# A change to a kernel

A Trainium2 kernel in Tile for eight cores. Each change is traced through the code before it is run; then its result is given, and at the end why.

## The inputs

From the reference program:

~~~python
kernel_name = 'mk_xattn_ffn_d1_seqx_r2_9a55a3'
~~~

The reference program's inputs, by name, type and shape, before any split over the cores:

~~~text
x: bfloat16 [2, 2048, 512]
ctx_1024: bfloat16 [2, 77, 512]
L0_xattn_Wq: bfloat16 [512, 512]
L0_xattn_bq: bfloat16 [512]
L0_xattn_Wk: bfloat16 [512, 512]
L0_xattn_bk: bfloat16 [512]
L0_xattn_Wv: bfloat16 [512, 512]
L0_xattn_bv: bfloat16 [512]
L0_xattn_Wo: bfloat16 [512, 512]
L0_xattn_bo: bfloat16 [512]
L0_ffn_Wg: bfloat16 [512, 2048]
L0_ffn_bg: bfloat16 [2048]
L0_ffn_Wu: bfloat16 [512, 2048]
L0_ffn_bu: bfloat16 [2048]
L0_ffn_Wd: bfloat16 [2048, 512]
L0_ffn_bd: bfloat16 [512]
L0_ffn_Wq: bfloat16 [512, 512]
L0_ffn_keys: bfloat16 [4, 64, 2, 64]
L0_ffn_down_embed: bfloat16 [2048, 512]
L0_ffn_up_embed: bfloat16 [2048, 512]
~~~

## The kernel

This version passes the check below.

~~~python
from contextlib import ExitStack
import concourse.bass as bass
from concourse import mybir
BF = mybir.dt.bfloat16
F32 = mybir.dt.float32
I32 = mybir.dt.int32
U32 = mybir.dt.uint32
ALU = mybir.AluOpType
ACTF = mybir.ActivationFunctionType
AX = mybir.AxisListType
H = 16
E = 32
S = 77
D = 512
NT = 4
SCALE = E ** -0.5
def input_shard_spec():
    return {
        "x": ("core_a", ("core_b", "hbm"), None),
        "ctx_1024": ("core_a", None, None),
    }
def kernel(tc, ins, outs):
    nc = tc.nc
    out = outs[0]
    pe, dve, act, pool, sp = nc.tensor, nc.vector, nc.scalar, nc.gpsimd, nc.sync
    with ExitStack() as st:
        cst = st.enter_context(tc.tile_pool(name="cst", bufs=1))
        wk = st.enter_context(tc.tile_pool(name="wk", bufs=2))
        mid = st.enter_context(tc.tile_pool(name="mid", bufs=1))
        est = ExitStack()
        ear = est.enter_context(tc.tile_pool(name="ear", bufs=1))
        ps2 = st.enter_context(tc.tile_pool(name="ps2", bufs=2, space=bass.MemoryType.PSUM))
        ps1 = st.enter_context(tc.tile_pool(name="ps1", bufs=4, space=bass.MemoryType.PSUM))
        def w2():
            return ps2.tile([128, 2, 512], F32, name="w2", tag="w2")
        def w1(dt=F32):
            return ps1.tile([128, 512 if dt == F32 else 1024], dt, name="w1", tag="w1")
        x_sb = ear.tile([128, NT, D], BF, name="x_sb")
        for T in range(NT):
            sp.dma_start(out=x_sb[:, T, :], in_=ins["x"][0, T * 128:T * 128 + 128, :])
        ctx_sb = ear.tile([S, D], BF, name="ctx_sb")
        act.dma_start(out=ctx_sb[:], in_=ins["ctx_1024"][0, :, :])
        act.preload_act_table_set("natural_log_exp_and_others")
        def load_w(eng, key, kc, n, name, pool_=cst, parts=1):
            t = pool_.tile([128, kc, n], BF, name=name)
            src = ins[key][:, :].rearrange("(c p) n -> p c n", p=128)
            m = n // parts
            for i in range(parts):
                eng.dma_start(out=t[:, :, i * m:i * m + m], in_=src[:, :, i * m:i * m + m])
            return t
        def load_t(key, n, name, pool_=ear):
            t = pool_.tile([128, 4, n], BF, name=name)
            sp.dma_start(out=t[:], in_=ins[key][:, :], transpose=True)
            return t
        wqT = load_t("L0_xattn_Wq", D, "wqT")
        wkT = load_t("L0_xattn_Wk", D, "wkT")
        wvT = load_t("L0_xattn_Wv", D, "wvT")
        wfT = load_t("L0_ffn_Wq", D, "wfT")
        woT = load_t("L0_xattn_Wo", D, "woT")
        wg = load_w(sp, "L0_ffn_Wg", 4, 2048, "wg", parts=2)
        wu = load_w(sp, "L0_ffn_Wu", 4, 2048, "wu", parts=2)
        dnT = load_t("L0_ffn_down_embed", 2048, "dnT", cst)
        wd = load_w(sp, "L0_ffn_Wd", 16, D, "wd")
        up = load_w(sp, "L0_ffn_up_embed", 16, D, "up")
        ones = ear.tile([128, 512], BF, name="ones")
        dve.memset(ones[:], 1.0)
        ident = cst.tile([128, 128], BF, name="ident")
        dve.memset(ident[:], 1.0)
        pool.affine_select(out=ident[:], in_=ident[:], pattern=[[-1, 128]], compare_op=ALU.is_equal,
                           fill=0.0, base=0, channel_multiplier=1)
        kbd = ear.tile([128, 4, 4, S], BF, name="kbd")
        dve.memset(kbd[:], 0.0)
        eps = cst.tile([128, 1], F32, name="eps")
        dve.memset(eps[:], 1e-5)
        bias_n = ear.tile([36, 128], BF, name="bias_n")
        for key, o, n in (("L0_xattn_bq", 0, 4), ("L0_ffn_bg", 4, 16), ("L0_ffn_bu", 20, 16)):
            pool.dma_start(out=bias_n[o:o + n, :], in_=ins[key][:].rearrange("(c p) -> c p", p=128))
        keys_n = ear.tile([64, 2, 4, 64], BF, name="keys_n")
        for p in range(2):
            pool.dma_start(out=keys_n[:, p], in_=ins["L0_ffn_keys"][:, :, p, :].rearrange("h k n -> k h n"))
        gbd = ear.tile([128, 4, 128], BF, name="gbd")
        pool.memset(gbd[:], 0.0)
        rows = ear.tile([128, 3, D], BF, name="rows")
        pool.memset(rows[:], 0.0)
        e0 = ear.tile([128, 128], BF, name="e0")
        dve.memset(e0[:], 0.0)
        dve.memset(e0[0:1, :], 1.0)
        for i, key in enumerate(("L0_xattn_bk", "L0_xattn_bv", "L0_xattn_bo")):
            pool.dma_start(out=rows[0:1, i, :], in_=ins[key][:].unsqueeze(0))
        nm = ear.tile([128, NT, 4, 32], BF, name="nm")
        pool.memset(nm[:], 0.0)
        sel = ear.tile([128, 4, 4, S], BF, name="sel")
        pool.memset(sel[:], 1.0)
        pool.affine_select(out=sel[:], in_=sel[:], pattern=[[-32, 4], [-1, 4], [0, S]],
                           compare_op=ALU.is_equal, fill=0.0, base=0, channel_multiplier=1)
        bd_b = ear.tile([128, D], BF, name="bd_b")
        pool.dma_start(out=bd_b[:], in_=ins["L0_ffn_bd"][:].partition_broadcast(128))
        iota_f = wk.tile([128, 128], F32, name="iota_f", bufs=1)
        pool.iota(iota_f[:], pattern=[[1, 128]], base=0, channel_multiplier=0, allow_small_or_imprecise_dtypes=True)
        iota_b = cst.tile([128, 128], BF, name="iota_b")
        pool.tensor_copy(iota_b[:], iota_f[:])
        x1 = cst.tile([128, NT, D], F32, name="x1")
        xn = ear.tile([128, NT, D], BF, name="xn")
        xnT = ear.tile([128, 4, 512], BF, name="xnT")
        hT = cst.tile([128, 4, 512], BF, name="hT")
        hb = ear.tile([128, NT, D], BF, name="hb")
        ctxT = ear.tile([128, 4, S], BF, name="ctxT")
        qT = ear.tile([128, 4, 512], BF, name="qT")
        vv = ear.tile([S, D], BF, name="vv")
        G = cst.tile([128, 4, 512], BF, name="G")
        bias = cst.tile([128, 36], F32, name="bias")
        vc, ac_ = dve.tensor_copy, act.copy
        state = {}
        def stats(src, key):
            stt = wk.tile([128, 6], F32, name="bn6")
            dve.bn_stats(stt[:], src)
            mv = wk.tile([128, 2], F32, name="bn2", bufs=4)
            dve.bn_aggr(mv[:], stt[:])
            state[key] = mv
        def rstd(key):
            mv = state[key]
            rs = wk.tile([128, 1], F32, name="rstd", bufs=4)
            act.activation(rs[:], mv[:, 1:2], ACTF.Ln, bias=eps[:], scale=1.0)
            act.activation(rs[:], rs[:], ACTF.Exp, scale=-0.5)
            state[key] = mv, rs
        def norm(src, dst, key):
            mv, rs = state[key]
            dve.tensor_scalar(dst, src, mv[:, 0:1], rs[:], op0=ALU.subtract, op1=ALU.mult)
        def tr(src, key):
            pt = w1(BF)
            for dc in range(4):
                pe.transpose(pt[:, dc * 128:dc * 128 + 128], src[:, dc * 128:dc * 128 + 128], ident[:])
            state[key] = pt
        def tr_copy(dst, key, copy=None):
            (copy or ac_)(dst, state[key][:, 0:512].rearrange("p (c t) -> p c t", c=4))
        def queries(hf, oc, eng):
            pq = w1()
            c0 = hf * 256
            for dc in range(4):
                pe.matmul(pq[:, 0:256], wqT[:, dc, oc * 128:oc * 128 + 128], xnT[:, dc, c0:c0 + 256], start=dc == 0, stop=dc == 3)
            o = qT[:, oc, c0:c0 + 256]
            if eng is act:
                act.activation(o, pq[:, 0:256], ACTF.Identity, bias=bias[:, oc:oc + 1], scale=1.0)
            else:
                dve.tensor_scalar(o, pq[:, 0:256], bias[:, oc:oc + 1], None, op0=ALU.add)
        def queries2(o2):
            pq = w2()
            for j in range(2):
                oc = 2 * o2 + j
                for dc in range(4):
                    pe.matmul(pq[:, j, 0:256], wqT[:, dc, oc * 128:oc * 128 + 128], xnT[:, dc, 256:512], start=dc == 0, stop=dc == 3)
            for j in range(2):
                oc = 2 * o2 + j
                act.activation(qT[:, oc, 256:512], pq[:, j, 0:256], ACTF.Identity, bias=bias[:, oc:oc + 1], scale=1.0)
        def keys():
            pkv = [w1()[:, 0:2 * S].rearrange("p (c s) -> p c s", c=2) for _ in range(2)]
            for oc in range(4):
                o = pkv[oc // 2][:, oc % 2, :]
                for dc in range(4):
                    pe.matmul(o, wkT[:, dc, oc * 128:oc * 128 + 128], ctxT[:, dc, :], start=dc == 0, stop=False)
                pe.matmul(o, rows[:, 0, oc * 128:oc * 128 + 128], e0[:, 0:S], start=False, stop=True)
            for j in range(2):
                for g in range(4):
                    (ac_, vc)[j](kbd[32 * g:32 * g + 32, 2 * j:2 * j + 2, g, :], pkv[j][32 * g:32 * g + 32])
        def warm(n):
            pw = w1()
            for _ in range(n):
                pe.matmul(pw[:], ones[:, 0:128], ones[:], start=True, stop=True)
        def values():
            pv = w1()
            for dc in range(4):
                pe.matmul(pv[0:S, :], ctxT[:, dc, :], wvT[:, dc, :], start=dc == 0, stop=False)
            pe.matmul(pv[0:S, :], e0[:, 0:S], rows[:, 1, :], start=False, stop=True)
            ac_(vv[:], pv[0:S, :])
        def row_max(T, ocs=range(4)):
            for oc in ocs:
                pm = w1()
                pe.matmul(pm[:, 0:4 * S], qT[:, oc, T * 128:T * 128 + 128], kbd[:, oc, :, :], start=True, stop=True)
                dve.tensor_reduce(nm[:, T, :, oc], pm[:, 0:4 * S].rearrange("p (g s) -> p g s", g=4),
                                  axis=AX.X, op=ALU.max, negate=True)
        def max_t(hf):
            pn = w1(BF)
            for i in range(2):
                pe.transpose(pn[:, i * 128:i * 128 + 128], nm[:, 2 * hf + i].rearrange("p g o -> p (g o)"), ident[:])
            nmT = ear.tile([128, 256], BF, name="nmT", bufs=2)
            dve.tensor_copy(nmT[:], pn[:, 0:256])
            PT = ear.tile([S, H, 256], BF, name="PT", bufs=2)
            atT = ear.tile([128, 4, 256], BF, name="atT", bufs=2)
            state["h", hf] = nmT, PT, atT
        def probs(hf, oc):
            nmT, PT, _ = state["h", hf]
            c0 = hf * 256
            pp = w2()
            ppv = pp[0:S].rearrange("p j (a t) -> p (j a) t", a=2)
            for g in range(4):
                pe.matmul(ppv[:, g, :], kbd[:, oc, g, :], qT[:, oc, c0:c0 + 256], start=True, stop=False)
                pe.matmul(ppv[:, g, :], sel[:, g, oc, :], nmT[:], start=False, stop=True)
            act.activation(PT[:, 4 * oc:4 * oc + 4, :], ppv, ACTF.Exp, scale=SCALE)
        def attend(hf, o2):
            _, PT, atT = state["h", hf]
            if hf:
                po = w2()
                pa, pz = po[:, 0, :], po[:, 1, :]
            else:
                pa, pz = w1()[:], w1()[:]
            for oc in (2 * o2, 2 * o2 + 1):
                c = (oc % 2) * 256
                for k in range(2):
                    for g in range(4):
                        h = 4 * oc + g
                        pe.matmul((pa, pz)[k][32 * g:32 * g + 32, c:c + 256], ones[0:S, 0:32] if k else vv[:, h * 32:h * 32 + 32],
                                  PT[:, h, :], start=True, stop=True, tile_position=(0, 32 * g))
            state["at", hf, o2] = pa, pz
        def inv(hf, o2):
            pa, pz = state["at", hf, o2]
            rs = wk.tile([128, 512], F32, name="rs")
            act.activation(rs[:], pz, ACTF.Ln)
            act.activation(rs[:], rs[:], ACTF.Exp, scale=-1.0)
            state["at", hf, o2] = pa, rs
        def scale(hf, o2):
            pa, rs = state["at", hf, o2]
            atT = state["h", hf][2]
            dve.tensor_tensor(atT[:, 2 * o2:2 * o2 + 2, :].rearrange("p c t -> p (c t)"), pa, rs[:], op=ALU.mult)
        def project(T, n=0):
            atT = state["h", T // 2][2]
            px = w1()
            for _ in range(n):
                pe.matmul(px[:], ones[:, 0:128], ones[:], start=True, stop=True)
            pe.matmul(px[:], ident[:], x_sb[:, T, :], start=True, stop=False)
            pe.matmul(px[:], e0[:], rows[:, 2, :], start=False, stop=False)
            for oc in range(4):
                pe.matmul(px[:], atT[:, oc, (T % 2) * 128:(T % 2) * 128 + 128], woT[:, oc, :], start=False, stop=oc == 3)
            state["px", T] = px[:]
        def fold_keys():
            pkk = w1(BF)
            for p in range(2):
                for hp in range(2):
                    c = p * 2 + hp
                    pe.transpose(pkk[:, c * 64:c * 64 + 64], keys_n[:, p, 2 * hp:2 * hp + 2, :].rearrange("k h n -> k (h n)"),
                                 ident[0:64, 0:64])
            for j in range(2):
                ac_(gbd[64 * j:64 * j + 64, :, 64 * j:64 * j + 64],
                    pkk[64 * j:64 * j + 64, 0:256].rearrange("p (c k) -> p c k", c=4))
        def fold(dc, copy):
            pg = w1()
            for c in range(4):
                pe.matmul(pg[:, c * 128:c * 128 + 128], wfT[:, c, dc * 128:dc * 128 + 128], gbd[:, c, :],
                          start=True, stop=True)
            copy(G[:, dc, :], pg[:])
        xT_ = lambda T: xnT[:, :, T * 128:T * 128 + 128]
        hT_ = lambda T: hT[:, :, T * 128:T * 128 + 128]
        def simil(T):
            psim = w1()
            for dc in range(4):
                pe.matmul(psim[:], hT[:, dc, T * 128:T * 128 + 128], G[:, dc, :], start=dc == 0, stop=dc == 3)
            sim = mid.tile([128, 512], F32, name="sim", bufs=NT)
            ac_(sim[:], psim[:])
            return sim
        pmlp = {}
        def mlp_mm(f, *halves):
            if f not in pmlp:
                if f % 2:
                    pmlp[f] = w1()[:], w1()[:]
                else:
                    pp = w2()
                    pmlp[f] = pp[:, 0, :], pp[:, 1, :]
            c0, n = (halves[0] * 256, 256 * len(halves))
            for j, w in enumerate((wg, wu)):
                for dc in range(4):
                    pe.matmul(pmlp[f][j][:, c0:c0 + n], w[:, dc, f * 128:f * 128 + 128], hT[:, dc, c0:c0 + n],
                              start=dc == 0, stop=dc == 3)
        px_ = lambda T: state["px", T]
        with tc.manual_schedule(engines={mybir.EngineType.PE, mybir.EngineType.Activation, mybir.EngineType.DVE}):
            warm(5)
            pt = w1(BF)
            for dc in range(4):
                pe.transpose(pt[:, dc * 128:dc * 128 + S], ctx_sb[:, dc * 128:dc * 128 + 128], ident[0:S, 0:S])
            ac_(ctxT[:], pt[:, 0:512].rearrange("p (c t) -> p c t", c=4)[:, :, 0:S])
            warm(4)
            for T in range(2):
                stats(x_sb[:, T, :], T + 10)
                rstd(T + 10)
            norm(x_sb[:, 0, :], xn[:, 0, :], 10)
            tr(xn[:, 0, :], 10)
            warm(2)
            stats(x_sb[:, 2, :], 12)
            tr_copy(xT_(0), 10)
            norm(x_sb[:, 1, :], xn[:, 1, :], 11)
            tr(xn[:, 1, :], 11)
            rstd(12)
            tr_copy(xT_(1), 11)
            bias_p = w1(BF)
            pe.transpose(bias_p[:, 0:36], bias_n[:], ident[0:36, 0:36])
            warm(2)
            ac_(bias[:], bias_p[:, 0:36])
            stats(x_sb[:, 3, :], 13)
            rstd(13)
            queries(0, 0, act)
            norm(x_sb[:, 2, :], xn[:, 2, :], 12)
            norm(x_sb[:, 3, :], xn[:, 3, :], 13)
            queries(0, 1, dve)
            tr(xn[:, 2, :], 12)
            queries(0, 2, act)
            tr(xn[:, 3, :], 13)
            queries(0, 3, dve)
            keys()
            tr_copy(xT_(2), 12)
            tr_copy(xT_(3), 13)
            row_max(0)
            queries2(0)
            row_max(1, (0, 1))
            values()
            row_max(1, (2, 3))
            queries2(1)
            fold_keys()
            max_t(0)
            fold(0, ac_)
            fold(1, ac_)
            probs(0, 0)
            row_max(2)
            probs(0, 1)
            row_max(3)
            probs(0, 2)
            probs(0, 3)
            attend(0, 0)
            inv(0, 0)
            max_t(1)
            attend(0, 1)
            inv(0, 1)
            scale(0, 0)
            scale(0, 1)
            probs(1, 0)
            probs(1, 1)
            project(0)
            project(1)
            stats(px_(0), 0)
            rstd(0)
            stats(px_(1), 1)
            rstd(1)
            probs(1, 2)
            probs(1, 3)
            norm(px_(0), hb[:, 0, :], 0)
            tr(hb[:, 0, :], 20)
            norm(px_(1), hb[:, 1, :], 1)
            tr(hb[:, 1, :], 21)
            vc(x1[:, 0, :], px_(0))
            vc(x1[:, 1, :], px_(1))
            tr_copy(hT_(0), 20, vc)
            tr_copy(hT_(1), 21, vc)
            fold(2, vc)
            fold(3, vc)
            attend(1, 0)
            inv(1, 0)
            attend(1, 1)
            inv(1, 1)
            sims = [simil(0), simil(1)]
            scale(1, 0)
            scale(1, 1)
            project(2)
            project(3)
            stats(px_(2), 2)
            rstd(2)
            norm(px_(2), hb[:, 2, :], 2)
            mlp_mm(0, 0)
            tr(hb[:, 2, :], 22)
            stats(px_(3), 3)
            rstd(3)
            norm(px_(3), hb[:, 3, :], 3)
            tr_copy(hT_(2), 22, vc)
            mlp_mm(1, 0)
            tr(hb[:, 3, :], 23)
            tr_copy(hT_(3), 23, vc)
            ac_(x1[:, 2, :], px_(2))
            ac_(x1[:, 3, :], px_(3))
        for T in range(NT):
            pool.tensor_tensor(x1[:, T, :], x1[:, T, :], bd_b[:], op=ALU.add)
        est.close()
        lat = st.enter_context(tc.tile_pool(name="lat", bufs=1, reuse_waits="tile"))
        Rt = []
        for i in range(2):
            r = lat.tile([128, 32, 4, 16], BF, name=f"R{i}")
            pool.memset(r[:], 0.0)
            Rt.append(r)
        CT = lat.tile([128, 16, 512], BF, name="CT")
        def topk(T, sim, v8, i8, s8, k8):
            t = T % 2
            for j in range(8):
                dve.max(v8[:, t, j, :], sim[:, j * 64:j * 64 + 64])
                dve.max_index(i8[:, t, j, :], v8[:, t, j, :], sim[:, j * 64:j * 64 + 64])
            alls = wk.tile([128, 4, 8, 8], F32, name="alls")
            dve.tensor_tensor(alls[:], v8[:, t, 0:4, :].unsqueeze(3).to_broadcast([128, 4, 8, 8]),
                              v8[:, t, 4:8, :].unsqueeze(2).to_broadcast([128, 4, 8, 8]), op=ALU.add)
            for h in range(4):
                a64 = alls[:, h].rearrange("p a b -> p (a b)")
                dve.max(s8[:, t, h, :], a64)
                dve.max_index(k8[:, t, h, :], s8[:, t, h, :], a64)
        def picks(v8, i8, s8, k8):
            NH = 8
            N = NH * 8
            tmp = lambda shape, dt, name: mid.tile(shape, dt, name=name, bufs=1)
            s8f = s8[:].rearrange("p t h k -> p (t h) k")
            e8 = tmp([128, NH, 8], F32, "e8")
            dve.tensor_tensor(e8[:], s8f, s8f[:, :, 0:1].to_broadcast([128, NH, 8]), op=ALU.subtract)
            act.activation(e8[:], e8[:], ACTF.Exp)
            z8 = tmp([128, NH, 1], F32, "z8")
            dve.tensor_reduce(z8[:, :, 0], e8[:], axis=AX.X, op=ALU.add)
            dve.reciprocal(z8[:], z8[:])
            w8 = tmp([128, N], F32, "w8")
            dve.tensor_tensor(w8[:].rearrange("p (n k) -> p n k", k=8), e8[:], z8[:].to_broadcast([128, NH, 8]),
                              op=ALU.mult)
            i8f = tmp([128, 2, 8, 8], BF, "i8f")
            dve.tensor_copy(i8f[:], i8[:])
            gat = []
            for half in range(2):
                ai = tmp([128, N], U32, f"ai{half}")
                k8f = k8[:].rearrange("p t h k -> p (t h k)")
                if half == 0:
                    dve.tensor_scalar(ai[:], k8f, 3, None, op0=ALU.logical_shift_right)
                else:
                    dve.tensor_scalar(ai[:], k8f, 7, None, op0=ALU.bitwise_and)
                af = tmp([128, N], BF, f"af{half}")
                dve.tensor_copy(af[:], ai[:])
                oh = tmp([128, N, 8], BF, f"oh{half}")
                dve.tensor_tensor(oh[:], af[:].unsqueeze(2).to_broadcast([128, N, 8]),
                                  iota_b[:, 0:8].unsqueeze(1).to_broadcast([128, N, 8]), op=ALU.is_equal)
                for t in range(2):
                    o = oh[:, t * 32:t * 32 + 32, :].rearrange("p (h k) a -> p h k a", h=4)
                    dve.tensor_tensor(o, o, i8f[:, t, 4 * half:4 * half + 4, :].unsqueeze(2).to_broadcast([128, 4, 8, 8]),
                                      op=ALU.mult)
                g = tmp([128, N], F32, f"g{half}")
                dve.tensor_reduce(g[:], oh[:], axis=AX.X, op=ALU.add)
                gat.append(g)
            idx = tmp([128, N], F32, "idx")
            dve.scalar_tensor_tensor(idx[:], gat[0][:], 64.0, gat[1][:], op0=ALU.mult, op1=ALU.add)
            idi = tmp([128, N], I32, "idi")
            dve.tensor_scalar(idi[:], idx[:], 2047.0, None, op0=ALU.min)
            idT = tmp([128, N], I32, "idT")
            dve.transpose(idT[:], idi[:])
            wT = tmp([128, N], F32, "wT")
            dve.transpose(wT[:], w8[:])
            vi = tmp([128, N], I32, "vi")
            dve.tensor_scalar(vi[:], idT[:], 127, None, op0=ALU.bitwise_and)
            ci = tmp([128, N], I32, "ci")
            dve.tensor_scalar(ci[:], idT[:], 7, None, op0=ALU.logical_shift_right)
            v2 = lat.tile([128, N, 2], BF, name="v2", bufs=2)
            dve.tensor_copy(v2[:], vi[:].unsqueeze(2).to_broadcast([128, N, 2]))
            c2 = lat.tile([128, N, 2], BF, name="c2", bufs=2)
            dve.tensor_copy(c2[:], ci[:].unsqueeze(2).to_broadcast([128, N, 2]))
            wb = lat.tile([128, N], BF, name="wb", bufs=2)
            dve.tensor_copy(wb[:], wT[:])
            return v2, c2, wb
        def onehots(T, v2, c2, wb):
            t = T % 2
            L = lat.tile([128, 32, 64, 2], BF, name="L", bufs=2)
            dve.tensor_tensor(L[:], iota_b[:].rearrange("p (v o) -> p v o", o=2).unsqueeze(1).to_broadcast([128, 32, 64, 2]),
                              v2[:, t * 32:t * 32 + 32, :].unsqueeze(2).to_broadcast([128, 32, 64, 2]), op=ALU.is_equal)
            oc = wk.tile([128, 32, 8, 2], BF, name="oc")
            dve.tensor_tensor(oc[:], iota_b[:, 0:16].rearrange("p (v o) -> p v o", o=2).unsqueeze(1).to_broadcast([128, 32, 8, 2]),
                              c2[:, t * 32:t * 32 + 32, :].unsqueeze(2).to_broadcast([128, 32, 8, 2]), op=ALU.is_equal)
            R = Rt[T % 2]
            for q in range(4):
                p0 = 32 * q
                pool.tensor_tensor(R[p0:p0 + 32, :, q, :], oc[p0:p0 + 32].rearrange("p g a o -> p g (a o)"),
                                   wb[p0:p0 + 32, t * 32:t * 32 + 32].unsqueeze(2).to_broadcast([32, 32, 16]), op=ALU.mult)
            return L, R
        def combine(T, L, R):
            for half in range(2):
                pc = w2()
                pcv = pc[:].rearrange("p a (g u) -> p (a g) u", u=64)
                for gg in range(16):
                    g = half * 16 + gg
                    pe.matmul(pcv[:, gg, :], L[:, g].rearrange("p v o -> p (v o)"), R[:, g].rearrange("p q c -> p (q c)"),
                              start=True, stop=True)
                pr = pcv.rearrange("p g (q c) -> p q c g", q=4)
                for q in range(4):
                    t0 = T * 128 + q * 32 + half * 16
                    act.copy(CT[:, :, t0:t0 + 16], pr[:, q])
        def route(hf):
            v8 = mid.tile([128, 2, 8, 8], F32, name="v8", bufs=2)
            i8 = mid.tile([128, 2, 8, 8], U32, name="i8", bufs=2)
            s8 = mid.tile([128, 2, 4, 8], F32, name="s8", bufs=2)
            k8 = mid.tile([128, 2, 4, 8], U32, name="k8", bufs=2)
            for T in (2 * hf, 2 * hf + 1):
                topk(T, sims[T], v8, i8, s8, k8)
            return picks(v8, i8, s8, k8)
        hm = lat.tile([128, 16, 512], BF, name="hm")
        def mlp(f):
            mlp_mm(f, *((1,) if f < 2 else (0, 1)))
            pg, pu = pmlp[f]
            sg = wk.tile([128, 512], BF, name="sg", bufs=3)
            act.activation(sg[:], pg, ACTF.Silu, bias=bias[:, 4 + f:5 + f], scale=1.0)
            ub = wk.tile([128, 512], BF, name="ub", bufs=3)
            act.activation(ub[:], pu, ACTF.Identity, bias=bias[:, 20 + f:21 + f], scale=1.0)
            dve.tensor_tensor(hm[:, f, :], ub[:], sg[:], op=ALU.mult)
        hs = lat.tile([128, 16, 512], BF, name="hs")
        def expert(c):
            pp = w2()
            for j in range(2):
                for dc in range(4):
                    pe.matmul(pp[:, j, :], dnT[:, dc, (c + j) * 128:(c + j) * 128 + 128], hT[:, dc, :],
                              start=dc == 0, stop=dc == 3)
            act.activation(hs[:, c:c + 2, :], pp[:], ACTF.Silu)
        def weigh(T):
            t0 = T * 128
            dve.tensor_tensor(hs[:, :, t0:t0 + 128], hs[:, :, t0:t0 + 128], CT[:, :, t0:t0 + 128], op=ALU.mult)
        y = lat.tile([128, NT, D], BF, name="y")
        py = {}
        def down(T, part, d0, n):
            if part == 0:
                py[T, d0] = w1()
            a, w = ((hm, wd), (hs, up))[part]
            for f in range(16):
                pe.matmul(py[T, d0][:, 0:n], a[:, f, T * 128:T * 128 + 128], w[:, f, d0:d0 + n],
                          start=part == 0 and f == 0, stop=part == 1 and f == 15)
            if part:
                dve.tensor_tensor(y[:, T, d0:d0 + n], py[T, d0][:, 0:n], x1[:, T, d0:d0 + n], op=ALU.add)
        lr = {}
        with tc.manual_schedule(engines={mybir.EngineType.PE, mybir.EngineType.Activation}):
            for f in range(16):
                mlp(f)
                if f in (1, 2):
                    sims.append(simil(f + 1))
                if f == 4:
                    pk_ = route(0)
                    lr[0] = onehots(0, *pk_)
                    lr[1] = onehots(1, *pk_)
                if f == 10:
                    combine(0, *lr[0])
                if f == 12:
                    combine(1, *lr[1])
            for c in range(0, 16, 2):
                expert(c)
                if c == 4:
                    pk_ = route(1)
                    lr[2] = onehots(2, *pk_)
                    lr[3] = onehots(3, *pk_)
            weigh(0)
            weigh(1)
            down(0, 0, 0, D)
            combine(2, *lr[2])
            down(0, 1, 0, D)
            down(1, 0, 0, D)
            combine(3, *lr[3])
            down(1, 1, 0, D)
            weigh(2)
            weigh(3)
        ev = [cst.tile([128, 2, 8 * D], BF, name="evA", tag="dnT"), cst.tile([128, 2, 8 * D], BF, name="evB", tag="wg")]
        ov = out[:, :, :].flatten_outer_dims().rearrange("(r t p) d -> p r t d", r=8, p=128)
        pieces = [(T, 0, D) for T in range(NT - 1)] + [(NT - 1, 0, 256), (NT - 1, 256, 256)]
        with tc.collective(replica_groups=[list(range(8))], shared_outs=[ev[0][:], ev[1][:]], sems=len(pieces)) as cc:
            dst = []
            for i, (T, d0, n) in enumerate(pieces):
                if T > 1:
                    down(T, 0, d0, n)
                    down(T, 1, d0, n)
                yy = y[:, T, d0:d0 + n]
                e = ev[T // 2][:, T % 2, 8 * d0:8 * d0 + 8 * n].rearrange("p (r d) -> p r d", r=8)
                cc.remote_dma_broadcast_einops(e, yy, remote_sem=cc.sems[i], repeat="R p f -> S p R f")
                dst.append(e)
            for i, (T, d0, n) in enumerate(pieces):
                cc.wait_inc(cc.sems[i], 16, acquire=[dst[i]])
                for r0 in (0, 4):
                    (sp if r0 else act).dma_start(out=ov[:, r0:r0 + 4, T, d0:d0 + n], in_=dst[i][:, r0:r0 + 4])
~~~

## The check

Each version is built for the chip and then run in the instruction-level simulator with its race detector on. The run must end, and the outputs must be finite and agree with the reference within bounds. A version can fail by a data race, a semaphore race, a deadlock, NaN or inf, wrong values, a read of memory that it has not written, or a refusal by the build. The simulator fills memory that was never written with NaN and refuses most reads of bytes that still belong to an earlier tile. Tile gives a tile its slot at its first write; tiles of one tag take their slots in the order in which the code first writes them, while other ready work may be reordered; a deadlock over slots is found when the kernel is built.

## Change 1, to the kernel above

~~~diff
--- before.py
+++ after.py
@@ -1,6 +1,7 @@
 from contextlib import ExitStack
 import concourse.bass as bass
 from concourse import mybir
+from concourse.libnrt import PhysicalAddress, get_dma_mask_from_physical, logical_to_physical_core_id
 BF = mybir.dt.bfloat16
 F32 = mybir.dt.float32
 I32 = mybir.dt.int32
@@ -544,20 +545,31 @@
             down(1, 1, 0, D)
             weigh(2)
             weigh(3)
-        ev = [cst.tile([128, 2, 8 * D], BF, name="evA", tag="dnT"), cst.tile([128, 2, 8 * D], BF, name="evB", tag="wg")]
+        ev = [cst.tile([128, 2, 8 * D], BF, name="evA", tag="wg"), cst.tile([128, 2, 8 * D], BF, name="evB", tag="wu")]
+        for e in ev:
+            pool.memset(e[:], 0.0)
         ov = out[:, :, :].flatten_outer_dims().rearrange("(r t p) d -> p r t d", r=8, p=128)
         pieces = [(T, 0, D) for T in range(NT - 1)] + [(NT - 1, 0, 256), (NT - 1, 256, 256)]
+        dst = [ev[T // 2][:, T % 2, 8 * d0:8 * d0 + 8 * n].rearrange("p (r d) -> p r d", r=8) for T, d0, n in pieces]
+        for T, d0, n in pieces:
+            if T > 1:
+                down(T, 0, d0, n)
+                down(T, 1, d0, n)
         with tc.collective(replica_groups=[list(range(8))], shared_outs=[ev[0][:], ev[1][:]], sems=len(pieces)) as cc:
-            dst = []
+            for arm in tc.SwitchCoreId([mybir.EngineType.Pool], n=256):
+                r = arm.logical % 8
+                phys = [logical_to_physical_core_id(arm.logical - r + k, arm.node_id_4, trn_type="TRN2") for k in range(8)]
+                mask = [get_dma_mask_from_physical(phys[k], phys[0]) for k in range(8)]
+                root = PhysicalAddress.from_phys(phys[0], node_id=arm.node_id_4)
+                if r == 0:
+                    cc.wait_entry_barrier(synchronizes=[ev[0][:], ev[1][:]])
+                for i, (T, d0, n) in enumerate(pieces):
+                    if r:
+                        cc.remote_dma(dst[i][:, r], y[:, T, d0:d0 + n], remote_sem=cc.sems[i], pid=root.pnc,
+                                      routing_id=root.rid, dma_engine_mask=mask[r])
+                    else:
+                        cc.wait_inc(cc.sems[i], sum(bin(mask[k]).count("1") for k in range(1, 8)), acquire=[dst[i]])
             for i, (T, d0, n) in enumerate(pieces):
-                if T > 1:
-                    down(T, 0, d0, n)
-                    down(T, 1, d0, n)
-                yy = y[:, T, d0:d0 + n]
-                e = ev[T // 2][:, T % 2, 8 * d0:8 * d0 + 8 * n].rearrange("p (r d) -> p r d", r=8)
-                cc.remote_dma_broadcast_einops(e, yy, remote_sem=cc.sems[i], repeat="R p f -> S p R f")
-                dst.append(e)
-            for i, (T, d0, n) in enumerate(pieces):
-                cc.wait_inc(cc.sems[i], 16, acquire=[dst[i]])
-                for r0 in (0, 4):
-                    (sp if r0 else act).dma_start(out=ov[:, r0:r0 + 4, T, d0:d0 + n], in_=dst[i][:, r0:r0 + 4])
+                act.dma_start(out=ov[:, 0, T, d0:d0 + n], in_=y[:, T, d0:d0 + n])
+                for j, (r0, r1) in enumerate(((1, 4), (4, 8))):
+                    (sp, act)[j].dma_start(out=ov[:, r0:r1, T, d0:d0 + n], in_=dst[i][:, r0:r1])
~~~

### Trace

1. The diff, hunk by hunk.
   - Hunk 1 imports three names: `PhysicalAddress`, `get_dma_mask_from_physical` and `logical_to_physical_core_id`.
   - `ev` moves from tags `dnT`, `wg` to tags `wg`, `wu` of pool `cst` (bufs=1).
   - A `pool.memset` of both `ev` tiles to 0.0 is new.
   - `dst` is built ahead as five views, and `down` for T = 2, 3 moves in front of the collective.
   - The broadcast goes. A `tc.SwitchCoreId` on Pool takes its place, with `cc.remote_dma` for r = 1..7 and `cc.wait_entry_barrier` plus five `cc.wait_inc` for r = 0.
   - The output DMA of slot 0 now reads `y`; the other slots are split 1..3 (sp) and 4..7 (act).

2. Tags and bytes. `evA` is `[128, 2, 8 * D]` in BF: 2 × 4096 × 2 = 16384 bytes per partition. `wg` and `wu` are `[128, 4, 2048]` in BF: 4 × 2048 × 2 = 16384. The slot does not grow. The tag `wg` was already addressed by its name, and `wu` is made by the same `load_w` with `name=name`. Space is closed by equal sizes.

3. When do the slots come free? `wg` and `wu` are read only in `mlp_mm`, `for j, w in enumerate((wg, wu))`. The last such call is `mlp(15)`, before the expert loop. The first write of `evA` is the memset, so it needs the PE to be done with f = 15. The PE order up to f = 15 needs from Pool only `R` for T = 0, 1, used by `combine` at f = 10 and 12, and those multiplies come earlier in the code. The tag `dnT`, used by `expert` up to c = 14, is now never reused. No cycle arises over slots.

4. Does the memset hold up Pool work that the PE needs? Pool still owes the multiplies of `onehots(2)` and `onehots(3)`, traced before the memset, and `combine(2)` and `combine(3)` wait on them. If the memset went ahead of them, it would wait only for f = 15, which needs none of them. Either order ends. The operand is an SBUF tile, legal for GpSimd.

5. The moved `down`. Pieces are (0,0,512), (1,0,512), (2,0,512), (3,0,256), (3,256,256). `if T > 1` runs the last three, each part 0 then part 1. Each takes one `w1`, a ring of four 2 KiB banks; the `py` tiles of T = 0 and 1 are read out by the add into `y`. For (3,256,256), `py[T, d0][:, 0:n]` is a fresh tile with its own start at f = 0 of part 0 and stop at f = 15 of part 1, so each chain is alone in its tile. `weigh(2)` and `weigh(3)` precede. Order and values are as in the removed lines.

6. Views. For i = 0, `ev[0][:, 0, 0:4096]` gives r = 8, d = 512. For i = 2, `ev[1][:, 0, 0:4096]`. For i = 3, `ev[1][:, 1, 0:2048]` gives 8 × 256, and for i = 4, `2048:4096`. The five are disjoint and fill both tiles. `dst[i][:, r]` is `[128, n]`, equal in shape to `y[:, T, d0:d0 + n]`, and steps partitions only in dim 0.

7. Who writes the bytes that the output DMAs read? On root, slots 1..7 come from the seven remote DMAs, and slot 0 of `dst` is not read because `in_=y[:, T, d0:d0 + n]` serves it. On cores 1..7, `dst[i][:, r0:r1]` holds the memset zeros. So no never-written read appears on any core.

8. The semaphore counts. The removed wait was 16 for eight senders, so a sender added less than 16 there. Now root waits for `sum(bin(mask[k]).count("1") for k in range(1, 8))`, and the sender r uses exactly `dma_engine_mask=mask[r]` made by the same call on `phys[r], phys[0]`. Each participating engine posts +1, as the Trainium skill states for DMA completion ("DMA: Bandwidth & Descriptors"). The wait then is for the full total of seven senders, so no subset meets it. Each piece has its own `cc.sems[i]`, so two pieces in flight share none. What increment the helper really gives a masked DMA is not printed. On cores 1..7 no one increments and no one waits.

9. Suspicion: can a sender write root's `ev` before root's memset, or while root still reads `wg`? Only the arm `if r == 0` calls `cc.wait_entry_barrier(synchronizes=[ev[0][:], ev[1][:]])`. The senders call `cc.remote_dma` with no printed wait. The passing code sent by `remote_dma_broadcast_einops` with no printed wait either, and its destinations, declared in `shared_outs`, replaced `dnT` and `wg` too. That points to a barrier within the send call, with the explicit call needed on a core that sends nothing. The body of `remote_dma` is left out, so this stays a residual risk and not a finding.

10. Does root's output read follow arrival? The wait sits on Pool and carries `acquire=[dst[i]]`; the sp and act DMAs read `dst[i]` later in the code, outside the switch. The access recorded by acquire orders them behind the switch. On other cores the switch merely takes another arm. The slot-0 DMA reads `y` after its DVE add, and targets rows disjoint from slots 1..7.

11. Deadlock in the switch? Root waits for five arrivals, piece 0 first. Senders wait at most on the cores' ready signals, and root's follows root's memset and not root's arm. Senders need no data from each other and root sends none. The chain ends. Transposing DMAs (`load_t`) finish before the matmuls that feed `y`, so on each sender they precede its sends; on root the memset of `evA` follows f = 15, after the loads of `wqT` through `woT`. `dnT` is loaded on root by a transpose which `memset` does not wait for, but it is queued on sp with those, and the Tile notes say that transposes are serialized against remote-DMA sends.

12. Values. On root, slot r gets core r's `y`, with `r = arm.logical % 8`, matching the rank order of `ov`'s `r`. Root's `out` is complete: 8 × 4 × 128 rows. On cores 1..7, `ov[:, 0]` gets that core's own `y` and rows of r = 1..7 get zeros. Those outputs differ grossly from the full result. Whether the check reads all eight outputs or core 0's only is not printed; there is only an `input_shard_spec`. The memset of zeros and the unconditional store show a form in which only root's output is meant to count.

13. Weighing. Tags, PSUM, shapes and counts close by the lines. Two matters hang on unprinted parts: whether the outputs of cores 1..7 are compared (wrong values, certain on every schedule if so) and whether `cc.remote_dma` waits for root's entry (a race if not). The riskiest new access is the remote write into `dst[i][:, r]` on root, closed by the memset ahead of the collective with `shared_outs` and the full sum in `cc.wait_inc`. The forecast is a pass, with wrong values as the strongest alternative.

Verdict before the run: it passes the check (chance of passing: 62 in 100).

### Result

The version passed the check.

## Why change 1 passed

A near version read memory that it had not written, or went out of bounds:

~~~text
concourse.bass_interp.WorkerFailure: Worker process crashed during simulation: 4 (exit code 1), 5 (exit code 1), 7 (exit code 1)
Worker 4 raised RuntimeError: Attempt to read data for sbuf tensor evA_1559 (id: 180) accessed memory that's potentially conflicting with
- dnT_136 (line 53, id: 15)
(The other workers' errors are in this exception's `raised`, and on stderr.)
~~~

From that version to this one:

~~~diff
--- before.py
+++ after.py
@@ -546,5 +546,7 @@
             weigh(2)
             weigh(3)
-        ev = [cst.tile([128, 2, 8 * D], BF, name="evA", tag="dnT"), cst.tile([128, 2, 8 * D], BF, name="evB", tag="wg")]
+        ev = [cst.tile([128, 2, 8 * D], BF, name="evA", tag="wg"), cst.tile([128, 2, 8 * D], BF, name="evB", tag="wu")]
+        for e in ev:
+            pool.memset(e[:], 0.0)
         ov = out[:, :, :].flatten_outer_dims().rearrange("(r t p) d -> p r t d", r=8, p=128)
         pieces = [(T, 0, D) for T in range(NT - 1)] + [(NT - 1, 0, 256), (NT - 1, 256, 256)]
~~~

The place most likely to break is on the seven non-root cores. After the switch every core runs `in_=dst[i][:, r0:r1]` over slots 1 to 7. On a core with `r` non-zero, the sends put nothing there: `cc.remote_dma(dst[i][:, r], ...)` delivers to `pid=root.pnc`, and only root receives.

`pool.memset(e[:], 0.0)` keeps it right. It is each `ev` tile's local first write, so it claims the slot and defines every byte of `ev` that those cores store. The near version lacks that line and has `evA` on tag `dnT`. Its workers 4, 5 and 7 crash, worker 4 reading `evA_1559`, "potentially conflicting with" `dnT_136`: bytes still owned by the earlier tile. The message names the pair. It does not name the reading instruction, but the only printed reads of `ev` are the output DMAs.

The rule is the check's own: most reads of bytes that still belong to an earlier tile are refused, and this one was. The tag move alone would only change which earlier tile is met (not run). On root, slot 0 comes from `y`, and the reads of slots 1 to 7 are held by `acquire=[dst[i]]`. By the tools' rules the join pads the other arms to root's total, so those cores do not wait for ever.

On a chip. No chip run of this version is shown, and a pass in the simulator leaves that open.

The trace in hindsight. The forecast was right; step 7 decided it: the memset defines what cores 1 to 7 read.

Step 8, "no one increments and no one waits", is false: the join pads those arms up to root's total, and their later reads wait for it. Step 10, "The wait sits on Pool", is false: by default `cc.wait_inc` executes nothing, and later accesses to `dst[i]` wait. Step 11, "Root waits for five arrivals, piece 0 first", is false for the same reason: the five `cc.wait_inc` in root's arm hold no engine, and each output DMA that reads `dst[i]` waits for that piece's own count. Step 3, "needs from Pool only `R`", is false: `ident`, `sel` and `gbd` are also Pool-written, all earlier.

Step 9 and the senders' wait in step 11 rest on the unprinted body of `remote_dma`; step 12 left open whether all outputs are compared. The pass settles both for this check, though not the mechanism.

To carry over. When a broadcast becomes a gather to one root, check on every non-root core which local write defines the receive buffer before any unconditional read of it, and whose tile held that slot before.
